# Whole DLRM tower in direct Bass: gathers and one-hot matmul lookups, per-sample Gram matrices, triangle packing and a three-layer MLP

A Trainium2 kernel in raw Bass, reviewed for correctness before it was run.

## The reference

~~~python
import numpy as np
import jax
import jax.numpy as jnp
def _softmax(x, axis=-1):
    return jax.nn.softmax(x, axis=axis)
def _gelu(x):
    return jax.nn.gelu(x, approximate=True)
def _silu(x):
    return jax.nn.silu(x)
def _sigmoid(x):
    return jax.nn.sigmoid(x)
def _layernorm(x, axis=-1, eps=1e-05):
    m = jnp.mean(x, axis=axis, keepdims=True)
    v = jnp.var(x, axis=axis, keepdims=True)
    return (x - m) / jnp.sqrt(v + eps)
def _scatter_add(tgt, idx, src, axis=0):
    return tgt.at[idx].add(src)
def _segment_sum(src, seg, n):
    return jax.ops.segment_sum(src, seg, n)
kernel_name = 'mk_dlrm_tower_d1_rec_r8_26dd7d'
def setup_inputs(seed: int=0):
    np.random.seed(seed)
    _w = jnp.asarray
    def _rec_inputs():
        import jax
        import jax.numpy as jnp
        _tk = jax.random.key(seed)
        ids = jnp.stack([jax.random.randint(jax.random.fold_in(_tk, 200 + f), (512,), 0, v, jnp.int32) for f, v in enumerate([1250, 1250, 12500, 1000, 1000, 1250, 125000, 1250, 1000, 1250, 1000, 1000, 1250, 12500, 1000, 1250, 12500, 1000, 12500, 1000, 1000, 12500, 12500, 12500, 1000, 1000])], axis=1)
        tbl_0 = 0.05 * jax.random.normal(jax.random.fold_in(_tk, 500 + 0), (1250, 128), jnp.float32)
        tbl_1 = 0.05 * jax.random.normal(jax.random.fold_in(_tk, 500 + 1), (1250, 128), jnp.float32)
        tbl_2 = 0.05 * jax.random.normal(jax.random.fold_in(_tk, 500 + 2), (12500, 128), jnp.float32)
        tbl_3 = 0.05 * jax.random.normal(jax.random.fold_in(_tk, 500 + 3), (1000, 128), jnp.float32)
        tbl_4 = 0.05 * jax.random.normal(jax.random.fold_in(_tk, 500 + 4), (1000, 128), jnp.float32)
        tbl_5 = 0.05 * jax.random.normal(jax.random.fold_in(_tk, 500 + 5), (1250, 128), jnp.float32)
        tbl_6 = 0.05 * jax.random.normal(jax.random.fold_in(_tk, 500 + 6), (125000, 128), jnp.float32)
        tbl_7 = 0.05 * jax.random.normal(jax.random.fold_in(_tk, 500 + 7), (1250, 128), jnp.float32)
        tbl_8 = 0.05 * jax.random.normal(jax.random.fold_in(_tk, 500 + 8), (1000, 128), jnp.float32)
        tbl_9 = 0.05 * jax.random.normal(jax.random.fold_in(_tk, 500 + 9), (1250, 128), jnp.float32)
        tbl_10 = 0.05 * jax.random.normal(jax.random.fold_in(_tk, 500 + 10), (1000, 128), jnp.float32)
        tbl_11 = 0.05 * jax.random.normal(jax.random.fold_in(_tk, 500 + 11), (1000, 128), jnp.float32)
        tbl_12 = 0.05 * jax.random.normal(jax.random.fold_in(_tk, 500 + 12), (1250, 128), jnp.float32)
        tbl_13 = 0.05 * jax.random.normal(jax.random.fold_in(_tk, 500 + 13), (12500, 128), jnp.float32)
        tbl_14 = 0.05 * jax.random.normal(jax.random.fold_in(_tk, 500 + 14), (1000, 128), jnp.float32)
        tbl_15 = 0.05 * jax.random.normal(jax.random.fold_in(_tk, 500 + 15), (1250, 128), jnp.float32)
        tbl_16 = 0.05 * jax.random.normal(jax.random.fold_in(_tk, 500 + 16), (12500, 128), jnp.float32)
        tbl_17 = 0.05 * jax.random.normal(jax.random.fold_in(_tk, 500 + 17), (1000, 128), jnp.float32)
        tbl_18 = 0.05 * jax.random.normal(jax.random.fold_in(_tk, 500 + 18), (12500, 128), jnp.float32)
        tbl_19 = 0.05 * jax.random.normal(jax.random.fold_in(_tk, 500 + 19), (1000, 128), jnp.float32)
        tbl_20 = 0.05 * jax.random.normal(jax.random.fold_in(_tk, 500 + 20), (1000, 128), jnp.float32)
        tbl_21 = 0.05 * jax.random.normal(jax.random.fold_in(_tk, 500 + 21), (12500, 128), jnp.float32)
        tbl_22 = 0.05 * jax.random.normal(jax.random.fold_in(_tk, 500 + 22), (12500, 128), jnp.float32)
        tbl_23 = 0.05 * jax.random.normal(jax.random.fold_in(_tk, 500 + 23), (12500, 128), jnp.float32)
        tbl_24 = 0.05 * jax.random.normal(jax.random.fold_in(_tk, 500 + 24), (1000, 128), jnp.float32)
        tbl_25 = 0.05 * jax.random.normal(jax.random.fold_in(_tk, 500 + 25), (1000, 128), jnp.float32)
        _rk = jax.random.fold_in(_tk, 7)
        r_dense_features = -0.000520686 + 1.00062 * jax.random.normal(jax.random.fold_in(_rk, 101), (512, 128), jnp.float32)
        W_top1 = 0.0405887 * jax.random.normal(jax.random.fold_in(_tk, 801), (607, 512), jnp.float32)
        W_top2 = 0.0441942 * jax.random.normal(jax.random.fold_in(_tk, 802), (512, 256), jnp.float32)
        W_top3 = 0.0625 * jax.random.normal(jax.random.fold_in(_tk, 803), (256, 1), jnp.float32)
        b_top1 = jnp.zeros((512,), jnp.float32)
        b_top2 = jnp.zeros((256,), jnp.float32)
        return (r_dense_features, ids, tbl_0, tbl_1, tbl_2, tbl_3, tbl_4, tbl_5, tbl_6, tbl_7, tbl_8, tbl_9, tbl_10, tbl_11, tbl_12, tbl_13, tbl_14, tbl_15, tbl_16, tbl_17, tbl_18, tbl_19, tbl_20, tbl_21, tbl_22, tbl_23, tbl_24, tbl_25, W_top1, b_top1, W_top2, b_top2, W_top3)
    r_dense_features, ids, tbl_0, tbl_1, tbl_2, tbl_3, tbl_4, tbl_5, tbl_6, tbl_7, tbl_8, tbl_9, tbl_10, tbl_11, tbl_12, tbl_13, tbl_14, tbl_15, tbl_16, tbl_17, tbl_18, tbl_19, tbl_20, tbl_21, tbl_22, tbl_23, tbl_24, tbl_25, W_top1, b_top1, W_top2, b_top2, W_top3 = _rec_inputs()
    def _L0_rec_setup():
        import jax, jax.numpy as jnp
        import numpy as np
        F = 26
        N = F + 1
        _TRIU_I, _TRIU_J = np.triu_indices(N, k=1)
        key = jax.random.key(seed)
        k1, k2 = jax.random.split(key)
        B, D = (2048, 128)
        dense_features = jax.random.normal(k1, (B, D), dtype=jnp.float32)
        sparse_features = jax.random.normal(k2, (B, F, D), dtype=jnp.float32)
        return {'dense_features': dense_features, 'sparse_features': sparse_features}
    _L0_rec_all = _L0_rec_setup()
    _L0_rec_in = {k: v for k, v in _L0_rec_all.items() if k in ()}
    del _L0_rec_all
    return {'r_dense_features': r_dense_features, 'ids': ids, 'tbl_0': tbl_0, 'tbl_1': tbl_1, 'tbl_2': tbl_2, 'tbl_3': tbl_3, 'tbl_4': tbl_4, 'tbl_5': tbl_5, 'tbl_6': tbl_6, 'tbl_7': tbl_7, 'tbl_8': tbl_8, 'tbl_9': tbl_9, 'tbl_10': tbl_10, 'tbl_11': tbl_11, 'tbl_12': tbl_12, 'tbl_13': tbl_13, 'tbl_14': tbl_14, 'tbl_15': tbl_15, 'tbl_16': tbl_16, 'tbl_17': tbl_17, 'tbl_18': tbl_18, 'tbl_19': tbl_19, 'tbl_20': tbl_20, 'tbl_21': tbl_21, 'tbl_22': tbl_22, 'tbl_23': tbl_23, 'tbl_24': tbl_24, 'tbl_25': tbl_25, 'W_top1': W_top1, 'b_top1': b_top1, 'W_top2': W_top2, 'b_top2': b_top2, 'W_top3': W_top3}
def reference(r_dense_features, ids, tbl_0, tbl_1, tbl_2, tbl_3, tbl_4, tbl_5, tbl_6, tbl_7, tbl_8, tbl_9, tbl_10, tbl_11, tbl_12, tbl_13, tbl_14, tbl_15, tbl_16, tbl_17, tbl_18, tbl_19, tbl_20, tbl_21, tbl_22, tbl_23, tbl_24, tbl_25, W_top1, b_top1, W_top2, b_top2, W_top3):
    import jax
    import jax.numpy as jnp
    def _L0_rec_ref(dense_features, sparse_features):
        import jax, jax.numpy as jnp
        import numpy as np
        F = 26
        N = F + 1
        _TRIU_I, _TRIU_J = np.triu_indices(N, k=1)
        combined = jnp.concatenate([dense_features[:, None, :], sparse_features], axis=1)
        interactions = jnp.einsum('bnd,bmd->bnm', combined, combined)
        interactions_flat = interactions[:, _TRIU_I, _TRIU_J]
        return jnp.concatenate([dense_features, interactions_flat], axis=1)
    e = jnp.stack([tbl_0[ids[:, 0]], tbl_1[ids[:, 1]], tbl_2[ids[:, 2]], tbl_3[ids[:, 3]], tbl_4[ids[:, 4]], tbl_5[ids[:, 5]], tbl_6[ids[:, 6]], tbl_7[ids[:, 7]], tbl_8[ids[:, 8]], tbl_9[ids[:, 9]], tbl_10[ids[:, 10]], tbl_11[ids[:, 11]], tbl_12[ids[:, 12]], tbl_13[ids[:, 13]], tbl_14[ids[:, 14]], tbl_15[ids[:, 15]], tbl_16[ids[:, 16]], tbl_17[ids[:, 17]], tbl_18[ids[:, 18]], tbl_19[ids[:, 19]], tbl_20[ids[:, 20]], tbl_21[ids[:, 21]], tbl_22[ids[:, 22]], tbl_23[ids[:, 23]], tbl_24[ids[:, 24]], tbl_25[ids[:, 25]]], axis=1)
    z = _L0_rec_ref(r_dense_features, e)
    z = z.reshape(z.shape[0], -1)
    h = jnp.concatenate([z, r_dense_features], axis=1)
    h = jnp.maximum(h @ W_top1 + b_top1, 0.0)
    h = jnp.maximum(h @ W_top2 + b_top2, 0.0)
    y = h @ W_top3
    return y
_drawn_inputs = setup_inputs
def setup_inputs(seed=0):
    import zlib
    import numpy as np
    out = dict(_drawn_inputs(seed))
    spreads = {'b_top1': (0.0, 0.1), 'b_top2': (0.0, 0.1)}
    factors = {}
    for name, (base, spread) in spreads.items():
        noise = np.random.default_rng([zlib.crc32(name.encode()), seed]).standard_normal(out[name].shape)
        drawn = base * np.exp(spread * noise) if base else spread * noise
        out[name] = jnp.asarray(drawn.astype(out[name].dtype))
    for name, factor in factors.items():
        out[name] = (out[name] * factor).astype(out[name].dtype)
    return out
~~~

## The kernel

A first version; none has passed the check yet.

The kernel computes the whole recommendation tower on one core with hand-placed semaphores. Eight tables of 1000 rows are looked up by one-hot matmuls on an exact three-way bf16 split; the other eighteen features are gathered by row and turned on the tensor engine. Each sample's 27 vectors give a Gram matrix by a 32-column matmul, which a 32x32 block transpose brings back to one sample per partition. The upper triangle is packed in nine strided copies and meets a rearranged first-layer weight, with the two dense blocks of that weight summed beforehand, and tiles of 128 samples are pipelined through the three layers.

~~~python
from contextlib import ExitStack
import numpy as np
import concourse.bass as bass
from concourse import mybir
ALU = mybir.AluOpType
ACT = mybir.ActivationFunctionType
F32 = mybir.dt.float32
BF16 = mybir.dt.bfloat16
I32 = mybir.dt.int32
I16 = mybir.dt.int16
P = 128
B = 512
D = 128
F = 26
N = F + 1
NPAD = 32
TILES = B // P
BANK = 512
H1, H2 = 512, 256
M1, M2 = H1 // P, H2 // P
ONEHOT_TABLES = [3, 4, 10, 11, 19, 20, 24, 25]
V = 1000
CH = 8
VP = V // CH
VP_A = VP // 16 * 16
NOH = len(ONEHOT_TABLES)
RING = 3
GATHERED = [f for f in range(F) if f not in ONEHOT_TABLES]
SOURCES = [0] + [f + 1 for f in GATHERED]
GROUPS = [SOURCES[i:i + 4] for i in range(0, len(SOURCES), 4)]
GPT = len(GROUPS)
NG = GPT * TILES
TRI = 3
TRIANGLE = []
_at = 0
for _i in range(0, N, TRI):
    TRIANGLE.append((_i, N - 1 - _i, _at))
    _at += TRI * (N - 1 - _i)
ZC = -(-_at // P)
ZUSED = _at
def runs(features):
    out = []
    for slot, n in enumerate(features):
        if out and out[-1][1] + out[-1][2] == n:
            out[-1][2] += 1
        else:
            out.append([slot, n, 1])
    return out
def weight_rows():
    first_row = [D + sum(N - 1 - a for a in range(i)) for i in range(N)]
    out = []
    for i, length, at in TRIANGLE:
        for u in range(TRI):
            row, z, left = first_row[i + u], at + u * length, N - 1 - (i + u)
            if out and out[-1][0] + out[-1][2] == row and out[-1][1] + out[-1][2] == z:
                out[-1][2] += left
            elif left > 0:
                out.append([row, z, left])
    cut = []
    for row, z, left in out:
        while left:
            k = min(left, P - z % P)
            cut.append((row, z, k))
            row, z, left = row + k, z + k, left - k
    return cut
def build(nc, dense, ids, ids_by_table, tables, w1, b1, w2, b2, w3, constants, out):
    with ExitStack() as ctx:
        def sb(name, shape, dt):
            return ctx.enter_context(nc.sbuf_tensor(name, shape, dt))
        def sem(name):
            return ctx.enter_context(nc.semaphore(name))
        consts = sb("consts", [P, P + CH], F32)
        ident, row_id = consts[:, 0:P], consts[:, P:P + CH]
        ids_sb = sb("ids_sb", [P, TILES, F], I32)
        dense_sb = sb("dense_sb", [P, TILES, D], F32)
        rows_sb = sb("rows_sb", [P, TILES, len(GATHERED), D], F32)
        xt = sb("xt", [P, B, NPAD], F32)
        table_sb = sb("table_sb", [VP, RING, CH * D], F32)
        rest_sb = sb("rest_sb", [VP, RING, CH * D], F32)
        last_sb = sb("last_sb", [VP, RING, CH * D], BF16)
        idrow32 = sb("idrow32", [P, RING, B], I32)
        idrow16 = sb("idrow16", [P, RING, B], I16)
        onehot = sb("onehot", [VP, RING, CH, B], BF16)
        zz = sb("zz", [P, N + 1, NPAD], F32)
        z = sb("z", [P, ZC * P], F32)
        zt = sb("zt", [P, 2, ZC, P], F32)
        h1 = sb("h1", [P, 2, M1, P], F32)
        h2 = sb("h2", [P, 2, M2, P], F32)
        w1z = sb("w1z", [P, ZC, H1], F32)
        w1d = sb("w1d", [P, 3, H1], F32)
        w2_sb = sb("w2_sb", [P, M1, H2], F32)
        w3_sb = sb("w3_sb", [P, M2], F32)
        b1_sb = sb("b1_sb", [P, M1], F32)
        b2_sb = sb("b2_sb", [P, M2], F32)
        y_sb = sb("y_sb", [1, B], F32)
        def bank(name, banks=1):
            return ctx.enter_context(nc.psum_tensor(name, [P, banks, BANK], F32))
        ps_a = bank("ps_a", 2)
        ps_rows = bank("ps_rows", 2)
        ps_gram = bank("ps_gram", 2)
        ps_z = bank("ps_z")
        ps_h2 = bank("ps_h2")
        lookups = ps_a
        SPB = P // 4 // 2
        ids_landed = sem("ids_landed")
        consts_landed = sem("consts_landed")
        dense_landed = sem("dense_landed")
        w1d_landed = sem("w1d_landed")
        w1z_landed = sem("w1z_landed")
        layers_landed = sem("layers_landed")
        idrow_landed = [sem(f"idrow_landed{i}") for i in range(RING)]
        table_landed = [sem(f"table_landed{i}") for i in range(RING)]
        group_landed = [sem(f"group_landed{g}") for g in range(NG)]
        w1z_zeroed = sem("w1z_zeroed")
        pads_zeroed = sem("pads_zeroed")
        w1d_summed = sem("w1d_summed")
        idrow16_ready = sem("idrow16_ready")
        onehot_ready = sem("onehot_ready")
        rest_ready = sem("rest_ready")
        last_ready = sem("last_ready")
        lookup_done = sem("lookup_done")
        lookup_copied = sem("lookup_copied")
        group_turned = sem("group_turned")
        group_copied = sem("group_copied")
        gram_done = sem("gram_done")
        blocks_turned = sem("blocks_turned")
        triangle_packed = sem("triangle_packed")
        z_turned = sem("z_turned")
        z_copied = sem("z_copied")
        h1_done = sem("h1_done")
        h1_low_ready = sem("h1_low_ready")
        h1_high_ready = sem("h1_high_ready")
        h2_done = sem("h2_done")
        h2_ready = sem("h2_ready")
        y_done = sem("y_done")
        y_copied = sem("y_copied")
        stored = sem("stored")
        def diagonal(i, length):
            flat, step = zz[:, :, :].rearrange("p m n -> p (m n)"), NPAD + 1
            first = i * step + 1
            return flat[:, first:first + TRI * step].rearrange("p (r l) -> p r l", r=TRI)[:, :, 0:length]
        W1Z = weight_rows()
        block = ctx.enter_context(nc.Block())
        @block.sync
        def _(sp):
            def load_table(h):
                s, f = h % RING, ONEHOT_TABLES[h]
                if h >= RING:
                    sp.wait_ge(lookup_done, h - RING + 1)
                sp.dma_start(idrow32[:, s, :], ids_by_table[f:f + 1, :].to_broadcast([P, B])).then_inc(idrow_landed[s], 16)
                rows = tables[f].rearrange("(p c) d -> p (c d)", c=CH)
                sp.dma_start(table_sb[0:VP_A, s, :], rows[0:VP_A, :]).then_inc(table_landed[s], 16)
                sp.dma_start(table_sb[VP_A:VP, s, :], rows[VP_A:VP, :]).then_inc(table_landed[s], 16)
            sp.dma_start(ids_sb[:, :, :], ids.rearrange("(t p) f -> p t f", p=P)).then_inc(ids_landed, 16)
            sp.dma_start(consts[:, :], constants).then_inc(consts_landed, 16)
            load_table(0)
            sp.dma_start(dense_sb[:, :, :], dense.rearrange("(t p) d -> p t d", p=P)).then_inc(dense_landed, 16)
            for h in range(1, RING):
                load_table(h)
            sp.dma_start(w1d[:, 0, :], w1[0:D, :]).then_inc(w1d_landed, 16)
            sp.dma_start(w1d[:, 1, :], w1[w1.shape[0] - D:, :]).then_inc(w1d_landed, 16)
            load_table(RING)
            sp.wait_ge(w1z_zeroed, 1)
            for row, at, count in W1Z:
                sp.dma_start(w1z[at % P:at % P + count, at // P, :], w1[row:row + count, :]).then_inc(w1z_landed, 16)
            for h in range(RING + 1, NOH):
                load_table(h)
            sp.dma_start(w2_sb[:, :, :], w2.rearrange("(m p) n -> p m n", p=P)).then_inc(layers_landed, 16)
            with nc.allow_non_contiguous_dma(reason="biases and the last layer's weights: a value per partition"):
                sp.dma_start(w3_sb[:, :], w3.rearrange("(m p) o -> p (m o)", p=P)).then_inc(layers_landed, 16)
                sp.dma_start(b1_sb[:, :], b1.rearrange("(m p) -> p m", p=P)).then_inc(layers_landed, 16)
                sp.dma_start(b2_sb[:, :], b2.rearrange("(m p) -> p m", p=P)).then_inc(layers_landed, 16)
            sp.wait_ge(y_copied, TILES)
            sp.dma_start(out.rearrange("b o -> o b"), y_sb[:, :]).then_inc(stored, 16)
            sp.wait_ge(stored, 16)
        @block.gpsimd
        def _(pool):
            pool.wait_ge(ids_landed, 16)
            for t in range(TILES):
                for q, features in enumerate(GROUPS):
                    for n in features:
                        if n > 0:
                            f = n - 1
                            pool.indirect_dma_start(
                                rows_sb[:, t, GATHERED.index(f), :], None, tables[f],
                                bass.IndirectOffsetOnAxis(ids_sb[:, t, f:f + 1], 0),
                            ).then_inc(group_landed[GPT * t + q], 16)
        @block.tensor
        def _(pe):
            def lookup(h):
                s, o = h % RING, lookups[:, h % 2, :]
                if h >= 2:
                    pe.wait_ge(lookup_copied, h - 1)
                pe.wait_ge(table_landed[s], 32 * (h // RING + 1))
                high = table_sb[:, s, :].bitcast(BF16)
                middle = rest_sb[:, s, :].bitcast(BF16)
                for c in range(CH):
                    pe.wait_ge(onehot_ready, CH * h + c + 1)
                    pe.matmul(o, high[:, 2 * c * D + 1:2 * (c + 1) * D:2], onehot[:, s, c, :], start=(c == 0), stop=False)
                pe.wait_ge(rest_ready, h + 1)
                for c in range(CH):
                    pe.matmul(o, middle[:, 2 * c * D + 1:2 * (c + 1) * D:2], onehot[:, s, c, :], start=False, stop=False)
                pe.wait_ge(last_ready, h + 1)
                for c in range(CH):
                    last = pe.matmul(o, last_sb[:, s, c * D:(c + 1) * D], onehot[:, s, c, :], start=False, stop=(c == CH - 1))
                last.then_inc(lookup_done, 1)
            def turn_group(g):
                t, features = g // GPT, GROUPS[g % GPT]
                if g >= 2:
                    pe.wait_ge(group_copied, g - 1)
                if g == 0:
                    pe.wait_ge(consts_landed, 16)
                if 0 in features:
                    pe.wait_ge(dense_landed, 16)
                pe.wait_ge(group_landed[g], 16 * sum(n > 0 for n in features))
                for slot, n in enumerate(features):
                    src = rows_sb[:, t, GATHERED.index(n - 1), :] if n else dense_sb[:, t, :]
                    last = pe.transpose(ps_rows[:, g % 2, slot * P:(slot + 1) * P], src, ident)
                last.then_inc(group_turned, 1)
            def gram(t, half):
                if half == 0:
                    pe.wait_ge(group_copied, GPT * (t + 1))
                    pe.wait_ge(lookup_copied, NOH)
                    pe.wait_ge(pads_zeroed, t + 1)
                    if t:
                        pe.wait_ge(blocks_turned, t)
                for s in range(SPB):
                    for j in range(4):
                        x = xt[:, t * P + 32 * j + half * SPB + s, :]
                        last = pe.matmul(ps_gram[32 * j:32 * j + 32, half, s * N:(s + 1) * N], x, x[:, 0:N],
                                         start=True, stop=True)
                if half:
                    last.then_inc(gram_done, 1)
            def turn_z(t):
                pe.wait_ge(triangle_packed, 2 * (t + 1))
                if t:
                    pe.wait_ge(z_copied, t)
                for c in range(ZC):
                    last = pe.transpose(ps_z[:, 0, c * P:(c + 1) * P], z[:, c * P:(c + 1) * P], ident)
                last.then_inc(z_turned, 1)
            def layer1_dense(t):
                if t == 0:
                    pe.wait_ge(w1d_summed, 1)
                else:
                    pe.wait_ge(h1_low_ready, t)
                    pe.wait_ge(h1_high_ready, t)
                for m in range(M1):
                    pe.matmul(ps_a[:, m // 2, (m % 2) * P:(m % 2 + 1) * P], w1d[:, 2, m * P:(m + 1) * P],
                              xt[:, t * P:(t + 1) * P, 0], start=(m % 2 == 0), stop=False, skip_group_check=True)
            def layer1_pairs(t):
                if t == 0:
                    pe.wait_ge(w1z_landed, 16 * len(W1Z))
                pe.wait_ge(z_copied, t + 1)
                for m in range(M1):
                    for c in range(ZC):
                        last = pe.matmul(ps_a[:, m // 2, (m % 2) * P:(m % 2 + 1) * P], w1z[:, c, m * P:(m + 1) * P],
                                         zt[:, t % 2, c, :], start=False, stop=(c == ZC - 1), skip_group_check=True)
                    if m % 2:
                        last.then_inc(h1_done, 1)
            def layer2(t):
                pe.wait_ge(layers_landed, 64)
                if t:
                    pe.wait_ge(y_copied, t)
                for k in range(M1):
                    if k == 0:
                        pe.wait_ge(h1_low_ready, t + 1)
                    if k == M1 // 2:
                        pe.wait_ge(h1_high_ready, t + 1)
                    for m in range(M2):
                        last = pe.matmul(ps_h2[:, 0, m * P:(m + 1) * P], w2_sb[:, k, m * P:(m + 1) * P], h1[:, t % 2, k, :],
                                         start=(k == 0 and m == 0), stop=(k == M1 - 1), skip_group_check=True)
                last.then_inc(h2_done, 1)
            def layer3(t):
                pe.wait_ge(h2_ready, t + 1)
                for k in range(M2):
                    last = pe.matmul(ps_h2[0:1, 0, H2:H2 + P], w3_sb[:, k:k + 1], h2[:, t % 2, k, :],
                                     start=(k == 0), stop=(k == M2 - 1))
                last.then_inc(y_done, 1)
            for h in range(NOH):
                lookup(h)
                turn_group(h)
            for g in range(NOH, 2 * GPT):
                turn_group(g)
            gram(0, 0)
            gram(0, 1)
            for t in range(TILES):
                if t + 1 < TILES:
                    if t == 0:
                        layer1_dense(t)
                    turn_z(t)
                    if t:
                        layer1_dense(t)
                    gram(t + 1, 0)
                    layer1_pairs(t)
                    gram(t + 1, 1)
                    layer2(t)
                    if t + 2 < TILES:
                        for g in range(GPT * (t + 2), GPT * (t + 3)):
                            turn_group(g)
                    layer3(t)
                else:
                    layer1_dense(t)
                    turn_z(t)
                    layer1_pairs(t)
                    layer2(t)
                    layer3(t)
        COPIES_ON_SCALAR = 4
        @block.vector
        def _(dve):
            def zero_pads(t):
                dve.memset(xt[:, t * P:(t + 1) * P, N:NPAD], 0.0).then_inc(pads_zeroed, 1)
            dve.memset(w1z[:, :, :], 0.0).then_inc(w1z_zeroed, 1)
            zero_pads(0)
            dve.wait_ge(consts_landed, 16)
            for h in range(NOH):
                s = h % RING
                dve.wait_ge(idrow16_ready, h + 1)
                if h >= RING:
                    dve.wait_ge(lookup_done, h - RING + 1)
                for c in range(CH):
                    dve.tensor_scalar(onehot[:, s, c, :], idrow16[0:VP, s, :], row_id[0:VP, c:c + 1], None,
                                      ALU.is_equal).then_inc(onehot_ready, 1)
                dve.wait_ge(table_landed[s], 32 * (h // RING + 1))
                dve.tensor_tensor(rest_sb[:, s, :], table_sb[:, s, :], table_sb[:, s, :].bitcast(BF16)[:, 1:2 * CH * D:2],
                                  ALU.subtract).then_inc(rest_ready, 1)
                dve.wait_ge(rest_ready, h + 1)
                dve.tensor_tensor(last_sb[:, s, :], rest_sb[:, s, :], rest_sb[:, s, :].bitcast(BF16)[:, 1:2 * CH * D:2],
                                  ALU.subtract).then_inc(last_ready, 1)
            dve.memset(z[:, ZUSED:], 0.0)
            dve.wait_ge(w1d_landed, 32)
            dve.tensor_tensor(w1d[:, 2, :], w1d[:, 0, :], w1d[:, 1, :], ALU.add).then_inc(w1d_summed, 1)
            for t in range(1, TILES):
                zero_pads(t)
            for t in range(TILES):
                dve.wait_ge(gram_done, t + 1)
                if t:
                    dve.wait_ge(triangle_packed, 2 * t)
                dve.transpose(zz[:, 0:N, :], ps_gram[:, :, 0:SPB * N].rearrange("p k (s m) -> p m k s", m=N)) \
                   .then_inc(blocks_turned, 1)
                dve.wait_ge(blocks_turned, t + 1)
                if t:
                    dve.wait_ge(z_turned, t)
                for i, length, at in TRIANGLE[:len(TRIANGLE) - COPIES_ON_SCALAR]:
                    last = dve.tensor_copy(
                        z[:, at:at + TRI * length].rearrange("p (r l) -> p r l", r=TRI),
                        diagonal(i, length))
                last.then_inc(triangle_packed, 1)
                dve.wait_ge(h1_done, 2 * (t + 1))
                if t == 0:
                    dve.wait_ge(layers_landed, 64)
                if t >= 2:
                    dve.wait_ge(h2_done, t - 1)
                for m in range(M1 // 2, M1):
                    last = dve.tensor_scalar(h1[:, t % 2, m, :], ps_a[:, 1, (m % 2) * P:(m % 2 + 1) * P],
                                             b1_sb[:, m:m + 1], 0.0, ALU.add, ALU.max)
                last.then_inc(h1_high_ready, 1)
        @block.scalar
        def _(act):
            def narrow_ids(h):
                s = h % RING
                act.wait_ge(idrow_landed[s], 16 * (h // RING + 1))
                if h >= RING:
                    act.wait_ge(onehot_ready, CH * (h - RING + 1))
                act.copy(idrow16[:, s, :], idrow32[:, s, :]).then_inc(idrow16_ready, 1)
            def copy_lookup(h):
                act.wait_ge(lookup_done, h + 1)
                act.copy(xt[:, :, ONEHOT_TABLES[h] + 1], lookups[:, h % 2, :]).then_inc(lookup_copied, 1)
            def copy_group(g):
                t = g // GPT
                act.wait_ge(group_turned, g + 1)
                for slot, n, count in runs(GROUPS[g % GPT]):
                    last = act.copy(
                        xt[:, t * P:(t + 1) * P, n:n + count],
                        ps_rows[:, g % 2, slot * P:(slot + count) * P].rearrange("p (n b) -> p b n", n=count))
                last.then_inc(group_copied, 1)
            def pack_triangle(t):
                act.wait_ge(blocks_turned, t + 1)
                if t:
                    act.wait_ge(z_turned, t)
                for i, length, at in TRIANGLE[len(TRIANGLE) - COPIES_ON_SCALAR:]:
                    last = act.copy(z[:, at:at + TRI * length].rearrange("p (r l) -> p r l", r=TRI),
                                    diagonal(i, length))
                last.then_inc(triangle_packed, 1)
            def copy_z(t):
                act.wait_ge(z_turned, t + 1)
                if t >= 2:
                    act.wait_ge(h1_done, 2 * (t - 1))
                act.copy(zt[:, t % 2, :, :], ps_z[:, 0, 0:ZC * P].rearrange("p (c b) -> p c b", c=ZC)).then_inc(z_copied, 1)
            def relu1_low(t):
                act.wait_ge(h1_done, 2 * t + 1)
                if t == 0:
                    act.wait_ge(layers_landed, 64)
                if t >= 2:
                    act.wait_ge(h2_done, t - 1)
                for m in range(M1 // 2):
                    last = act.activation(h1[:, t % 2, m, :], ps_a[:, 0, m * P:(m + 1) * P], ACT.Relu, bias=b1_sb[:, m:m + 1])
                last.then_inc(h1_low_ready, 1)
            def relu2(t):
                act.wait_ge(h2_done, t + 1)
                if t >= 2:
                    act.wait_ge(y_done, t - 1)
                for m in range(M2):
                    last = act.activation(h2[:, t % 2, m, :], ps_h2[:, 0, m * P:(m + 1) * P], ACT.Relu, bias=b2_sb[:, m:m + 1])
                last.then_inc(h2_ready, 1)
            def copy_y(t):
                act.wait_ge(y_done, t + 1)
                act.copy(y_sb[:, t * P:(t + 1) * P], ps_h2[0:1, 0, H2:H2 + P]).then_inc(y_copied, 1)
            narrow_ids(0)
            narrow_ids(1)
            for h in range(NOH):
                if h + 2 < NOH:
                    narrow_ids(h + 2)
                copy_lookup(h)
                copy_group(h)
            for g in range(NOH, 2 * GPT):
                copy_group(g)
            for t in range(TILES):
                pack_triangle(t)
                copy_z(t)
                relu1_low(t)
                if t + 2 < TILES:
                    for g in range(GPT * (t + 2), GPT * (t + 3)):
                        copy_group(g)
                relu2(t)
                copy_y(t)
_INPUTS = ["r_dense_features", "ids"] + [f"tbl_{f}" for f in range(F)] + ["W_top1", "b_top1", "W_top2", "b_top2", "W_top3"]
def kernel(**inputs):
    import concourse.bacc as bacc
    from concourse.bass_utils import run_bass_kernel_spmd
    nc = bacc.Bacc("TRN2", target_bir_lowering=False, num_devices=1)
    arrays = {name: np.ascontiguousarray(inputs[name]) for name in _INPUTS}
    arrays["ids_by_table"] = np.ascontiguousarray(np.asarray(inputs["ids"]).T)
    constants = np.zeros((P, P + CH), np.float32)
    constants[:, 0:P] = np.eye(P, dtype=np.float32)
    constants[:, P:] = np.arange(P * CH, dtype=np.float32).reshape(P, CH)
    arrays["constants"] = constants
    a = {name: nc.dram_tensor(name, x.shape, mybir.dt.from_np(x.dtype), kind="ExternalInput").ap()
         for name, x in arrays.items()}
    out = nc.dram_tensor("y", (B, 1), F32, kind="ExternalOutput").ap()
    build(nc, a["r_dense_features"], a["ids"], a["ids_by_table"], [a[f"tbl_{f}"] for f in range(F)],
          a["W_top1"], a["b_top1"], a["W_top2"], a["b_top2"], a["W_top3"], a["constants"], out)
    result = run_bass_kernel_spmd(nc, [arrays], core_ids=[0])
    return result.results[0]["y"]
~~~

## The check

The check is the build for the chip, then a run in the instruction-level simulator with its race detector on. The run must end, and the outputs must be finite and agree with the reference within bounds. The ways it can end:

A. it passes
B. a data race: two accesses to the same memory (SBUF, PSUM or DRAM) that nothing orders, a PSUM bank conflict among them
C. a semaphore race: a wait that different increments can meet, or an increment or clear that is not ordered with a wait and can change what the wait sees
D. deadlock or hang: instructions wait on each other for ever, whether the build finds the cycle, the simulator stops, or the run times out
E. NaN or inf turns up in an output or on the way
F. wrong values: finite, but they differ from the reference by more than the check allows
G. a read of memory that was never written or still holds another tile's data, or an access out of bounds
H. the build refuses the kernel: no space, an operand or instruction that the hardware rules do not allow, or a check of the builder such as low-precision accumulation
I. the chip stops the program with an error

## The review, before the run

**Lookup ring (RING = 3).**
- `load_table(h)` waits `lookup_done >= h-2`. Lookup h-3 itself waited for `last_ready`, `rest_ready` and `onehot_ready`, so every reader of `table_sb`, `idrow32` and the narrowed ids is finished.
- Each `table_landed[s]` gets two DMAs of 16, and the waits are `32 * (h // RING + 1)`. No third DMA can be in flight on that semaphore.
- `narrow_ids(h)` waits `onehot_ready >= 8(h-2)`, which frees its slot.
- The read of `rest_sb` on the vector engine that wrote it has its own `dve.wait_ge(rest_ready, h + 1)`.

**PSUM.** The tensors take 2+2+2+1+1 = 8 banks.
- Lookups alternate banks of `ps_a` behind `lookup_copied >= h-1`. The first layer enters only after `gram(0,0)` has waited `lookup_copied >= 8`.
- `layer1_dense` starts on even m, which clears the bits of the whole bank, so odd m overwrites. The Trainium skill's PSUM page gives this as a valid idiom for two groups on disjoint columns.
- ScalarE reads bank 0 after `h1_done >= 2t+1` while bank 1 is still being written. VectorE reads bank 1 after 2t+2.
- `ps_h2` is shared by layers 2 and 3. Layer 3 waits `h2_ready`, and the next layer 2 waits `y_copied`. By layer 3's start, both layer 2 sums are complete and read.
- `ps_gram` is rewritten only after `blocks_turned >= t`. `ps_rows` and `ps_z` are guarded by `group_copied` and `z_copied`.

**Two engines incrementing one semaphore.** `triangle_packed` is raised once per tile by both VectorE and ScalarE. Neither can raise it for tile t before `z_turned >= t`, and that needs the value 2t. So 2(t+1) has only one possible set of increments. `dve.wait_ge(triangle_packed, 2 * t)` also protects `zz` from being overwritten while ScalarE reads it.

**Progress.** Groups 10–14 are turned before `layer3(0)`. ScalarE copies them between `relu1_low(0)` and `relu2(0)`, so the two-bank ring moves. `gram(2,0)` needs `group_copied >= 15`, which was met in the previous trip. `layer2(t)` and VectorE's high half agree in order. No cycle found.

**Double buffers.** `zt`, `h1` and `h2` are reused at t >= 2, behind `h1_done >= 2(t-1)`, `h2_done >= t-1` and `y_done >= t-1` respectively. All are right.

**Indices.**
- Triangle lengths 26, 23, …, 2 times three give 378, so ZC = 3. The last diagonal slice ends at 793+99 = 892, within 896.
- Surplus entries fall in columns 27 and 28, which are zero because `xt` pads are zeroed, and their `w1z` rows are zero too.
- The tail `z[:, 378:384]` is cleared. It is ordered by VectorE's later increment of `triangle_packed`.
- Weight rows run 128–478 for pairs and 479–606 for the second dense block, so the sum in `w1d` is valid.
- After the block transpose, partition 32j+16k+s holds the sample that `gram` placed there.

**Uninitialised reads.** One-hot and table tiles use exactly 125 partitions. Each `xt` row is covered by 19 turned sources, 8 lookups and 5 pads. The transpose reads only the 432 written columns per bank.

**Numerics.** Truncating to 8 significant bits twice leaves at most 8, so the third bf16 part is exact. Ids below 1000 survive int16 and fp32 comparison. The rest is fp32.

**Space.** About 202,700 bytes per partition, against roughly 208 KiB usable by the skill's SBUF page.

**Least trust.** Legality at build is the weakest point.
- `dve.transpose(zz[:, 0:N, :], ...)` pairs a three-dimensional output with a four-dimensional strided PSUM input. Both have 864 elements per partition, but a strict shape check could object.
- `ps_gram[32 * j:32 * j + 32, ...]` reaches start partition 96 with no explicit tile position. The skill's TensorE page allows 0/32/64/96.
- The int32 to int16 `act.copy` and the `(m o)` merge of `w3` are smaller doubts.

Nothing in the code contradicts these uses.

A 0.67, B 0.07, C 0.03, D 0.03, E 0.01, F 0.05, G 0.02, H 0.11, I 0.01

Forecast: A

## The result

The version passed the check.

## Why

One run is shown, and it passed. No earlier try and no run with a part left out is shown, so each case marked "not run" below is reasoned from the code or a skill page.

**Lookup ring.** `load_table(h)` refills slot h % 3 after `sp.wait_ge(lookup_done, h - RING + 1)`. Lookup h-3 has by then passed its `onehot_ready`, `rest_ready` and `last_ready` waits, so the slot's vector and tensor readers are done. ScalarE's narrowing is done too, because the one-hots needed it. On ScalarE, `narrow_ids(h + 2)` stands before `copy_lookup(h)`. It needs only lookups 0 to h-1 finished, and those need copies no later than h-3, so no cycle closes. A wait one lower on `lookup_done` would let a DMA overwrite a table still being read (not run).

**Shared accumulation banks.** `layer1_dense` uses `start=(m % 2 == 0)`. The even m clears the written-bits of the whole bank, so the odd m overwrites, and `layer1_pairs` then adds to both. With `start=True` on every m, the odd m would clear the even m's bits. The first pair matmul would then replace the even m's dense part, giving finite wrong values (not run). The Trainium skill's page "PSUM — Partial Sum Buffer" describes this loss. `skip_group_check=True` appears on these matmuls, so the start flags themselves must be right.

**A semaphore with two producers.** VectorE and ScalarE each raise `triangle_packed` once per tile. Both wait for `z_turned` to reach t before packing tile t, and `turn_z(t - 1)` waits for the value 2t. So 2(t+1) has one possible set of increments. The same order keeps either engine from overwriting `z` before the previous tile's transposes have read it. It is also implied elsewhere: `copy_z(t - 1)`, earlier in ScalarE's program, has already waited for `z_turned` to reach t, and VectorE's earlier `h1_done` wait follows from that copy.

**`zz` between two readers.** `dve.wait_ge(triangle_packed, 2 * t)` holds the next block transpose until both engines have packed. The engine's read of its own output is held by `dve.wait_ge(blocks_turned, t + 1)`.

**Triangle packing.** Nine triples of lengths 26, 23, …, 2 take 378 columns for 351 pairs. The 27 surplus entries come from Gram columns 27 and 28. Those are zero because `zero_pads` clears `xt` columns 27 to 31 and `gram` waits `pads_zeroed`. The matching `w1z` rows are zero by the memset that `sp.wait_ge(w1z_zeroed, 1)` orders before the loads. Both sides must be written and finite: an unwritten `w1z` row would be a read of memory that was never written, and zero times NaN is NaN (not run). Row 27 of `zz` is never written, but the last triple reads only up to element 860, and row 27 starts at 864.

**Block transpose.** `gram` puts sample 32j+16·half+s in quadrant j. The view `"p k (s m) -> p m k s"` makes each run of 32 the index (half, s), so sample order returns to the partitions.

**Lookup numerics.** A 24-bit significand cut twice by 8 bits leaves at most 8, so three bf16 parts carry the table value exactly.

The pass shows that the build accepted the mixed-rank transpose, the quadrant outputs at partition 96 and the int32 to int16 copy. It does not show which waits are strictly needed, or how far the error lay from the bound.

## On a chip

The pass leaves open the chip's fp32 matmul accuracy and all timing; nothing shown measures either. Bank sharing rests on the code's semaphores: the skill's PSUM page says a collision ends in an error status and can corrupt data, and the simulator's race detector is the only evidence from a run here that none occurs.

## The review in hindsight

The forecast was right. Two steps decided it. One was counting `triangle_packed` to a single possible set of increments: "Neither can raise it for tile t before `z_turned >= t`, and that needs the value 2t." The other was recognising the even-m start as a clear of the whole bank followed by an overwrite.

The layout step, that partition 32j+16k+s holds the sample `gram` placed there, also mattered, since an error there would give finite wrong values without any race.

The review put its largest doubt on legality at build, with H at 0.11. The run answered that doubt; the printed code alone could not, as it does not show the builder's shape checks.

One real gap: "No cycle found" was argued for the group ring and layer 2, but not for the lookup phase. There ScalarE runs `narrow_ids(h + 2)`, which waits on a DMA that waits on `lookup_done`, before `copy_lookup(h)`, which frees a bank for a later lookup. Counting it shows slack, since the refill needs lookups only up to h-1, but the review did not write the count down.

## What to carry to other kernels

When two engines raise one semaphore, show for each waited value that only one set of increments can reach it; here a later wait on a consumer stops either engine from running a tile ahead.
When accumulation groups share a PSUM bank, count which matmul carries the start flag, because it clears the written-bits of the whole bank in the quadrants it writes.
When padding is multiplied by zero weights, check that both sides are written and finite.
When an engine issues work ahead of a copy that frees a buffer, count the prefetch distance against the ring as one check for a cycle.
